# Start-up weight scaling for the QKV and gate matrices: statistic, engines and semaphores, plus nearby warm-up counts and step order

A Trainium2 kernel in raw Bass, reviewed for correctness before it was run.

## The reference

~~~python
import numpy as np
import jax
import jax.numpy as jnp
def _softmax(x, axis=-1):
    return jax.nn.softmax(x, axis=axis)
def _gelu(x):
    return jax.nn.gelu(x, approximate=True)
def _silu(x):
    return jax.nn.silu(x)
def _sigmoid(x):
    return jax.nn.sigmoid(x)
def _layernorm(x, axis=-1, eps=1e-05):
    m = jnp.mean(x, axis=axis, keepdims=True)
    v = jnp.var(x, axis=axis, keepdims=True)
    return (x - m) / jnp.sqrt(v + eps)
def _scatter_add(tgt, idx, src, axis=0):
    return tgt.at[idx].add(src)
def _segment_sum(src, seg, n):
    return jax.ops.segment_sum(src, seg, n)
kernel_name = 'mk_sandwich_d1_jaxref_r4_043234'
def setup_inputs(seed: int=0):
    np.random.seed(seed)
    _w = jnp.asarray
    def _L0_attn_setup():
        import jax, jax.numpy as jnp
        import numpy as np
        D_MODEL = 256
        N_HEADS = 32
        HEAD_DIM = D_MODEL // N_HEADS
        EPS = 1e-05
        key = jax.random.key(seed)
        ks = jax.random.split(key, 6)
        B, S = (2, 512)
        scale = 1.0 / np.sqrt(D_MODEL)
        return {'x': jax.random.normal(ks[0], (B, S, D_MODEL), dtype=jnp.float32), 'Wqkv_w': jax.random.normal(ks[1], (3 * D_MODEL, D_MODEL), dtype=jnp.float32) * scale, 'Wqkv_b': jax.random.normal(ks[2], (3 * D_MODEL,), dtype=jnp.float32) * 0.01, 'gn_w': jnp.ones((D_MODEL,), dtype=jnp.float32), 'gn_b': jnp.zeros((D_MODEL,), dtype=jnp.float32), 'out_w': jax.random.normal(ks[3], (D_MODEL, D_MODEL), dtype=jnp.float32) * scale, 'out_b': jax.random.normal(ks[4], (D_MODEL,), dtype=jnp.float32) * 0.01}
    _L0_attn_in = _L0_attn_setup()
    def _L0_ffn_setup():
        import jax, jax.numpy as jnp
        import numpy as np
        TOP_K = 2
        def _ffn(x, gw, uw, dw):
            return jax.nn.silu(x @ gw.T) * (x @ uw.T) @ dw.T
        key = jax.random.key(seed)
        ks = jax.random.split(key, 8)
        w = lambda k, shape: jax.random.normal(k, shape, jnp.float32) * 0.02
        return dict(x=jax.random.normal(ks[0], (4, 512, 256), jnp.float32), gate_w=w(ks[1], (8, 256)), expert_gate=w(ks[2], (8, 704, 256)), expert_up=w(ks[3], (8, 704, 256)), expert_down=w(ks[4], (8, 256, 704)), shared_gate=w(ks[5], (704, 256)), shared_up=w(ks[6], (704, 256)), shared_down=w(ks[7], (256, 704)))
    _L0_ffn_in = _L0_ffn_setup()
    _d = {'L0_attn_x': _L0_attn_in['x'], 'L0_attn_Wqkv_w': _L0_attn_in['Wqkv_w'], 'L0_attn_Wqkv_b': _L0_attn_in['Wqkv_b'], 'L0_attn_gn_w': _L0_attn_in['gn_w'], 'L0_attn_gn_b': _L0_attn_in['gn_b'], 'L0_attn_out_w': _L0_attn_in['out_w'], 'L0_attn_out_b': _L0_attn_in['out_b'], 'L0_ffn_gate_w': _L0_ffn_in['gate_w'], 'L0_ffn_expert_gate': _L0_ffn_in['expert_gate'], 'L0_ffn_expert_up': _L0_ffn_in['expert_up'], 'L0_ffn_expert_down': _L0_ffn_in['expert_down'], 'L0_ffn_shared_gate': _L0_ffn_in['shared_gate'], 'L0_ffn_shared_up': _L0_ffn_in['shared_up'], 'L0_ffn_shared_down': _L0_ffn_in['shared_down']}
    _x0 = _d['L0_attn_x']
    _d['L0_attn_x'] = jax.random.normal(jax.random.fold_in(jax.random.key(seed), 1), (8, 512, 256), dtype=_x0.dtype)
    del _x0
    return _d
def reference(L0_attn_x, L0_attn_Wqkv_w, L0_attn_Wqkv_b, L0_attn_gn_w, L0_attn_gn_b, L0_attn_out_w, L0_attn_out_b, L0_ffn_gate_w, L0_ffn_expert_gate, L0_ffn_expert_up, L0_ffn_expert_down, L0_ffn_shared_gate, L0_ffn_shared_up, L0_ffn_shared_down):
    def _L0_attn_ref(x, Wqkv_w, Wqkv_b, gn_w, gn_b, out_w, out_b):
        import jax, jax.numpy as jnp
        import numpy as np
        D_MODEL = 256
        N_HEADS = 32
        HEAD_DIM = D_MODEL // N_HEADS
        EPS = 1e-05
        B, S, Dm = x.shape
        H, Dh = (N_HEADS, HEAD_DIM)
        qkv = x @ Wqkv_w.T + Wqkv_b
        qkv = qkv.reshape(B, S, 3, H, Dh)
        q, k, v = (qkv[:, :, 0], qkv[:, :, 1], qkv[:, :, 2])
        a = jnp.einsum('bthd,bshd->bhts', q, k)
        ctx = jnp.einsum('bhts,bshd->bthd', a, v)
        g = ctx.transpose(0, 2, 3, 1)
        mean = g.mean(axis=(2, 3), keepdims=True)
        var = ((g - mean) ** 2).mean(axis=(2, 3), keepdims=True)
        gh = (g - mean) * jax.lax.rsqrt(var + EPS)
        gh = gh * gn_w.reshape(H, Dh, 1) + gn_b.reshape(H, Dh, 1)
        ctx = gh.transpose(0, 3, 1, 2).reshape(B, S, Dm)
        return ctx @ out_w.T + out_b
    def _L0_ffn_ref(x, gate_w, expert_gate, expert_up, expert_down, shared_gate, shared_up, shared_down):
        import jax, jax.numpy as jnp
        import numpy as np
        TOP_K = 2
        def _ffn(x, gw, uw, dw):
            return jax.nn.silu(x @ gw.T) * (x @ uw.T) @ dw.T
        B, S, H = x.shape
        xf = x.reshape(-1, H)
        T = xf.shape[0]
        E = expert_gate.shape[0]
        shared = _ffn(xf, shared_gate, shared_up, shared_down)
        logits = xf @ gate_w.T
        probs = jax.nn.softmax(logits, axis=-1)
        topw, topi = jax.lax.top_k(probs, TOP_K)
        topw = topw / (topw.sum(-1, keepdims=True) + 1e-20)
        comb = jnp.zeros((T, E), xf.dtype).at[jnp.arange(T)[:, None], topi].add(topw)
        def body(acc, ws):
            gw, uw, dw, wcol = ws
            return (acc + _ffn(xf, gw, uw, dw) * wcol[:, None], None)
        routed, _ = jax.lax.scan(body, jnp.zeros_like(xf), (expert_gate, expert_up, expert_down, comb.T))
        return (shared + routed).reshape(B, S, H)
    x = L0_attn_x
    x = x + _layernorm(_L0_attn_ref(_layernorm(x, axis=-1), L0_attn_Wqkv_w, L0_attn_Wqkv_b, L0_attn_gn_w, L0_attn_gn_b, L0_attn_out_w, L0_attn_out_b), axis=-1)
    x = x + _layernorm(_L0_ffn_ref(_layernorm(x, axis=-1), L0_ffn_gate_w, L0_ffn_expert_gate, L0_ffn_expert_up, L0_ffn_expert_down, L0_ffn_shared_gate, L0_ffn_shared_up, L0_ffn_shared_down), axis=-1)
    return x
_drawn_inputs = setup_inputs
def setup_inputs(seed=0):
    import zlib
    import numpy as np
    out = dict(_drawn_inputs(seed))
    spreads = {'L0_attn_gn_w': (1.0, 0.2), 'L0_attn_gn_b': (0.0, 0.1)}
    factors = {}
    for name, (base, spread) in spreads.items():
        noise = np.random.default_rng([zlib.crc32(name.encode()), seed]).standard_normal(out[name].shape)
        drawn = base * np.exp(spread * noise) if base else spread * noise
        out[name] = jnp.asarray(drawn.astype(out[name].dtype))
    for name, factor in factors.items():
        out[name] = (out[name] * factor).astype(out[name].dtype)
    return out
~~~

## The kernel before

This version passed the check below.

Parts that the change does not touch are left out, as marked.

~~~python
from contextlib import ExitStack
import concourse.bass as bass
from concourse import mybir
F32 = mybir.dt.float32
F16 = mybir.dt.float16
I32 = mybir.dt.int32
BF16 = mybir.dt.bfloat16
ALU = mybir.AluOpType
ACT = mybir.ActivationFunctionType
AX = mybir.AxisListType
P = 128
B, S, D = 8, 512, 256
HD = 8
TOK = B * S
NT = S // P
KD = D // P
E = 8
F = 704
FC = 6
GU = 2 * F
GJ = GU // P
TW = 256
TT = TW // P
NTILE = 2 * TOK // TW + E - 1
NCOL = NTILE * TT
NTB = TOK // P
EPS = 1e-5
X_SCALE = 2.0 ** 11
SLOT_GU = 2 * KD * GU
SLOT_DN = FC * 2 * D
NSLOT = E + 1
NPRE = 7
ORDER = [("ctx",), ("G", 0), ("ctx_out",), ("G", 1), ("channel_stats",), ("H", 0), ("group_mean",), ("G", 2), ("H", 1), ("D", 0),
         ("G", 3), ("ln1_stats",), ("H", 2), ("group_var",), ("H", 3), ("ln1_apply",), ("G", 4), ("ctx_norm",), ("D", 1), ("G", 5),
         ("D", 2), ("turn1",), ("out",), ("H", 4), ("turn1_out",), ("G", 6), ("q",), ("G", 7), ("prep_max", 0), ("H", 5), ("lno_stats",),
         ("H", 6), ("lno_apply",), ("D", 3), ("q_out",), ("G", 8), ("x2",), ("H", 7), ("D", 4), ("D", 5), ("kv", 0), ("H", 8),
         ("kv_out", 0), ("ln2_apply",), ("prep_max", 1), ("prep_max", 2), ("G", 9), ("kv", 1), ("rows2",), ("G", 10), ("H", 9),
         ("kv_out", 1), ("kv", 2), ("prep_diag",), ("kv_out", 2), ("H", 10), ("kv", 3), ("prep_spread",), ("kv_out", 3), ("prep_scale",),
         ("D", 6), ("G", 11), ("state",), ("H", 11), ("D", 7), ("state_out",), ("prep", 0), ("D", 8), ("prep", 1), ("prep", 2), ("D", 9),
         ("D", 10), ("prep", 3), ("D", 11), ("logits",), ("logits_out",)]
START = [(-1, "busy", 12), (-1, "ln1_stats"), (-1, "busy", 4), (-1, "ln1_apply"), (-1, "turn1"), (-1, "busy", 14), (-1, "turn1_out"), (-1, "q"), (-1, "q_out"), (-1, "kv", 0),
         (-1, "kv_out", 0), (0, "prep_max", 0), (-1, "kv", 1), (0, "prep_max", 1), (-1, "kv_out", 1), (-1, "kv", 2), (0, "prep_max", 2),
         (-1, "kv_out", 2), (-1, "kv", 3), (0, "prep_diag"), (-1, "kv_out", 3), (-1, "state"), (-1, "state_out"), (0, "ctx"),
         (0, "ctx_out"), (0, "prep_spread"), (0, "channel_stats"), (0, "busy", 9), (0, "ln1_stats"), (0, "group_mean"), (0, "busy", 9), (0, "group_var"),
         (0, "busy", 8), (0, "ln1_apply"), (0, "turn1"), (0, "ctx_norm"), (0, "prep_scale"), (0, "turn1_out"), (0, "prep", 0), (0, "prep", 1), (0, "out"),
         (0, "lno_stats"), (0, "q"), (0, "prep", 2), (0, "lno_apply"), (0, "q_out"), (0, "busy", 10), (0, "kv", 0), (0, "kv_out", 0), (0, "kv", 1),
         (0, "kv_out", 1), (0, "kv", 2), (0, "kv_out", 2), (0, "x2"), (0, "ln2_apply"), (0, "kv", 3), (0, "turn2"), (0, "kv_out", 3),
         (0, "state"), (0, "xhl"), (0, "state_out"), (0, "rows2"), (0, "logits"), (0, "prep", 3), (0, "logits_out")]
PE_FIRST, PE_SECOND = tuple(range(B)), (0, B - 1)
def turned_before(b, by_pe):
    n = sum(c < b for c in by_pe)
    return n, b - n
FIRST_HALF = ("ln1_stats", "ln1_apply", "turn1", "turn1_out", "q", "q_out", "kv", "kv_out", "state", "state_out")
LAST_ORDER = [("ctx",), ("G", 0), ("ctx_out",), ("G", 1), ("channel_stats",), ("H", 0), ("group_mean",), ("H", 1), ("G", 2), ("group_var",),
         ("G", 3), ("H", 2), ("G", 4), ("ctx_norm",), ("H", 3), ("H", 4), ("out",), ("route_probs", 0), ("G", 5), ("lno_stats",),
         ("D", 0), ("G", 6), ("H", 5), ("G", 7), ("D", 1), ("D", 2), ("lno_apply",), ("G", 8), ("route_top1", 0), ("D", 3), ("H", 6),
# ... lines 57 to 59 left out
TAIL = [("route_top1", 1), ("route_top2", 1), ("G", 0), ("H", 0), ("route_slots",), ("G", 1), ("G", 2), ("H", 1), ("D", 0), ("G", 3),
# ... lines 61 to 65 left out
LATE = {divmod(17 * (s - NPRE) + at, FC): (kind, s, part)
        for s in range(NPRE, NSLOT)
        for at, kind, part in ((0, "max", 0), (2, "max", 1), (4, "max", 2), (6, "diag", 0), (7, "spread", 0), (8, "scale", 0),
                               (9, "prep", 0), (11, "prep", 1), (13, "prep", 2), (15, "prep", 3))}
GROUP = 4
DONE = [min(GROUP * b + 11, NTILE) for b in range(B)]
CTX, GMEAN, GVAR, OUT, TURN1, QU, TURN2, STATE, LOGIT = 0, 2, 3, 4, 6, 8, 14, 16, 17
KV_USES = [10, 11, 12, 13]
BANK = {CTX: 0, CTX + 1: 1, GMEAN: 2, GVAR: 3, OUT: 0, OUT + 1: 1, TURN1: 2, TURN1 + 1: 3, QU: 2, QU + 1: 3,
        10: 0, 11: 1, 12: 2, 13: 3, TURN2: 0, TURN2 + 1: 1, STATE: 2, LOGIT: 3}
USES_FIRST = [TURN1, TURN1 + 1, QU, QU + 1] + KV_USES + [STATE]
USES_SECOND = [CTX, CTX + 1, GMEAN, GVAR, OUT, OUT + 1, TURN2, TURN2 + 1, LOGIT]
TERMS = [(k, hw, hx) for k in range(KD) for hw, hx in ((0, 0), (0, 1), (1, 0))]
USES = {"ctx": (CTX, CTX + 1), "group_mean": (GMEAN,), "group_var": (GVAR,), "out": (OUT, OUT + 1), "turn1": (TURN1, TURN1 + 1), "q": (QU, QU + 1),
        "turn2": (TURN2, TURN2 + 1), "state": (STATE,), "logits": (LOGIT,)}
PROGRAM = [(step[0], step[1:]) for step in START]
PROGRAM += [(b, step) for b in range(1, B - 1) for step in ORDER if b < NPRE or not step[0].startswith("prep")]
PROGRAM += [(B - 1, step) for step in LAST_ORDER]
BANK_USES = [(b, n) for b, step in PROGRAM if not (step[0] == "turn1" and b + 1 not in PE_FIRST or step[0] == "turn2" and b not in PE_SECOND) for n in ((KV_USES[step[1]],) if step[0] == "kv" else USES.get(step[0], ()))]
def build(nc, x_in, gu_in, dn_in, wqkv_in, wout_in, cols_in, out):
    xf = x_in.rearrange("b s d -> (b s) d")
    of = out.rearrange("b s d -> (b s) d")
    with ExitStack() as ctx:
        def sb(name, cols, dt=F32, parts=P):
            return ctx.enter_context(nc.sbuf_tensor(name, [parts, cols], dt))
        def sem(name):
            return ctx.enter_context(nc.semaphore(name))
        xn2_d = nc.dram_tensor("xn2_d", (TOK, D + E), F32, kind="Internal").ap()
        x2_d = nc.dram_tensor("x2_d", (TOK, D), F32, kind="Internal").ap()
        acc_d = nc.dram_tensor("acc_d", (TOK + TT * P, D), F32, kind="Internal").ap()
# ... lines 96 to 112 left out
        NB = 6
# ... lines 114 to 163 left out
        PART = ((0, NTB - NT), (NTB - NT, NTB))
        def part_of(a, n, per=E):
            return a[:, PART[n][0] * per:PART[n][1] * per]
        OHB, POOL_H = 4, 1
        OHG = NTB // OHB
        OHR = 4
        oh_lo = [(wdn[:, (E - 1) * SLOT_DN + n * 1024:(E - 1) * SLOT_DN + (n + 1) * 1024] if n < OHR - 1 else attw[:, 2048:2560].bitcast(F16)).rearrange(
            "p (m h c) -> p m h c", m=2, h=OHB) for n in range(OHR)]
        OHI = 2 * OHB * NCOL
        OHS = 5
# ... lines 174 to 187 left out
        ps = [ctx.enter_context(nc.psum_tensor(f"ps{i}", [P, 512], F32)) for i in range(8)]
# ... lines 189 to 215 left out
        link_v = sem("link_v")
        link_p = sem("link_p")
        rows1_hi = sem("rows1_hi")
        rows1_made = sem("rows1_made")
        x1_turned = sem("x1_turned")
        xq_hi = sem("xq_hi")
        xq_lo = sem("xq_lo")
        gate_loaded = sem("gate_loaded")
        gate_made = sem("gate_made")
        gmean_made = sem("gmean_made")
        gvar_made = sem("gvar_made")
        q_made = sem("q_made")
        kv_made = sem("kv_made")
        state_made = sem("state_made")
        ctx_made = sem("ctx_made")
        gstat_made = sem("gstat_made")
        ctxn_made = sem("ctxn_made")
        nmr_made = sem("nmr_made")
        nmr2_made = sem("nmr2_made")
        o_scaled = sem("o_scaled")
        rows2_hi = sem("rows2_hi")
        rows2_made = sem("rows2_made")
        x2_turned = sem("x2_turned")
        xhl_made = sem("xhl_made")
        hi_x_made = sem("hi_x_made")
        logits_made = sem("logits_made")
        mx_made = sem("mx_made")
        diag_half = sem("diag_half")
        diag_made = sem("diag_made")
        max_spread = sem("max_spread")
        max_read = sem("max_read")
        scale_made = sem("scale_made")
        prep_hi = sem("prep_hi")
        prep_lo = sem("prep_lo")
        gu_done = sem("gu_done")
        silu_made = sem("silu_made")
        h_made = sem("h_made")
        hi_made = sem("hi_made")
        lo_made = sem("lo_made")
        dn_done = sem("dn_done")
        y_made = sem("y_made")
        y_stored = sem("y_stored")
        rt_link = sem("rt_link")
# ... lines 259 to 324 left out
        READ = {LOGIT: (logits_made, 1, 1), STATE: (state_made, 1, 1), GMEAN: (gmean_made, 1, 1), GVAR: (gvar_made, 1, 1)}
# ... lines 326 to 347 left out
        NG = 4
        block = ctx.enter_context(nc.Block())
        @block.sync
        def _(sp):
            def load_x(b):
                sp.dma_start(xn, xf[bass.ds(b * S, S), :].rearrange("(t p) d -> p t d", p=P)).then_inc(x_loaded, 16)
            load_x(0)
            sp.dma_start(colg[:, 0:KD * E + 12], cols_in).then_inc(gate_loaded, 16)
            sp.dma_start(early, wqkv_in.rearrange("p (k c) -> p k c", k=KD)).then_inc(wqkv_staged, 16)
            sp.dma_start(attw[:, 1536:2048], wout_in).then_inc(setup_loaded, 16)
            def load_stage(s, gu, dn):
                sp.dma_start(gu, gu_in[s]).then_inc(stage_loaded, 16)
                sp.dma_start(dn, dn_in[s]).then_inc(stage_loaded, 16)
            def stage_slot(s):
                sp.wait_ge(prep_lo, s * NG)
                load_stage(s, stg_gu, stg_dn)
            def turn1(b):
                sp.wait_ge(rows1_made, turned_before(b, PE_FIRST)[1] + 1)
                use_done(sp, b - 2, KV_USES[NT - 1])
# ... lines 367 to 463 left out
        def _(pool):
            g = nc.gpsimd
            g.memset(ident[:, :], 0.0).then_inc(link_p, 1)
            g.memset(ones[:, :], 1.0).then_inc(link_p, 1)
            g.memset(upper[:, :], 1.0).then_inc(link_p, 1)
            g.memset(mask[:, :], 1.0).then_inc(link_p, 1)
            g.memset(mhalf[:, :], -0.5).then_inc(link_p, 1)
            g.memset(ones16[:, :], 1.0).then_inc(link_p, 1)
            g.iota(iota_i, pattern=[[1, P]], base=0, channel_multiplier=0).then_inc(link_p, 1)
            pool.wait_ge(link_p, 7)
            g.affine_select(out=ident[:, :], in_=ident[:, :], compare_op=ALU.not_equal, fill=1.0, base=0,
                            pattern=[[-1, P]], channel_multiplier=1).then_inc(const_made, 1)
            g.affine_select(out=upper[:, :], in_=upper[:, :], compare_op=ALU.is_gt, fill=0.0, base=0,
                            pattern=[[1, P]], channel_multiplier=-1).then_inc(const_made, 1)
            m3 = mask[:, :].rearrange("p (h c) -> p h c", c=HD)
            g.affine_select(out=m3, in_=m3, compare_op=ALU.is_ge, fill=0.0, base=0,
                            pattern=[[-HD, P // HD], [0, HD]], channel_multiplier=1).then_inc(link_p, 1)
            pool.wait_ge(link_p, 8)
            g.affine_select(out=m3, in_=m3, compare_op=ALU.is_ge, fill=0.0, base=HD - 1,
                            pattern=[[HD, P // HD], [0, HD]], channel_multiplier=-1).then_inc(const_made, 1)
            g.tensor_copy(iota16[:, :], iota_i).then_inc(const_made, 1)
            g.iota(lohi_i[:, 0:NTB], pattern=[[P, NTB]], base=0, channel_multiplier=1).then_inc(link_p, 1)
            g.iota(posi[:, 0:E], pattern=[[-1, E]], base=E, channel_multiplier=0).then_inc(link_p, 1)
            pool.wait_ge(link_p, 10)
            g.tensor_copy(tokf[:, :], lohi_i[:, 0:NTB]).then_inc(const_made, 1)
            g.tensor_copy(rev[:, :], posi[:, 0:E]).then_inc(const_made, 1)
            g.tensor_copy(row_i[:, 0:1], lohi_i[:, 0:1]).then_inc(const_made, 1)
            def root(n, b, cols):
                pool.wait_ge(ve_made[n], b + 1)
                g.tensor_tensor(rstd[n][:, 0:cols], ve[n][:, 0:cols], mhalf[:, 0:cols], ALU.pow).then_inc(rstd_made[n], 1)
            def make_pick():
                g.memset(pick_f, 1.0).then_inc(pick_link, 1)
# ... lines 496 to 550 left out
            def mid_root(b):
                pool.wait_ge(cmb_ve, b + 1)
                g.tensor_tensor(rstd[0][:, :], ve[0][:, :], mhalf[:, :], ALU.pow).then_inc(cmb_rstd, 1)
            gather_x(0, 0, True)
            gather_x(1, 1, True)
            pool.wait_ge(y_stored, 16 * (2 * B + 1))
            pool.wait_ge(spare_rows, 16)
# ... lines 558 to 565 left out
                    scatter(i)
                    if j == 0:
                        mid_root(b)
            for i in range(NTILE - 3, NTILE):
                scatter(i)
                if i == NTILE - 3:
                    mid_root(B - 2)
            for h in range(2):
                pool.wait_ge(cmb_ve, B + h)
                g.tensor_tensor(rstd[1 + h][:, 0:2], ve[1 + h][:, 0:2], mhalf[:, 0:2], ALU.pow).then_inc(cmb_rstd, 1)
        @block.scalar
        def _(act):
            a = nc.scalar
            act.sem_inc(y_made, 2 * TT)
            act.sem_inc(y_stored, 16)
            act.wait_ge(wqkv_staged, 16)
            act.wait_ge(wscale_made, 1)
            def weight_hi(lo, hi):
                a.activation(wqkvT[:, 0, :, lo:hi], early[:, :, lo:hi], ACT.Copy, scale=colv[:, 12:13]).then_inc(w_hi_made, 1)
            weight_hi(0, D)
            def gate_up(t, c, slot):
                q = t * FC + c
                act.wait_ge(gu_done, q + 1)
                passed(act)
                if c < FC - 1:
                    a.activation(silu[:, c % 2 * TW:(c % 2 + 1) * TW], gu_ps[c % 2][:, 0:TW], ACT.Silu,
                                 scale=scale_of(slot, 0)).then_inc(silu_made, 1)
                else:
                    a.activation(silu[64:P, TW:2 * TW], gu_ps[1][0:64, 0:TW], ACT.Silu,
                                 scale=scale_of(slot, 0, 0, 64)).then_inc(silu_made, 1)
            def hidden_hi(t, c):
                q = t * FC + c
# ... lines 598 to 628 left out
            def prep(s, n, gu, dn):
                act.wait_ge(scale_made, s + 1)
                wait(act, prep_lo, s * NG)
                a.activation(piece_of(s, 0, n), staged(gu, dn, n), ACT.Copy, scale=pw[:, 4 + n // KD:5 + n // KD]).then_inc(prep_hi, 1)
            def route_probs(n):
                act.wait_ge(diff_made, n + 1)
                a.activation(part_of(r_p, n), part_of(r_t, n), ACT.Exp).then_inc(exp_made, 1)
            for b, step in PROGRAM:
# ... lines 637 to 657 left out
                if kind == "kv_out":
                    t = step[1]
                    use_done(act, b, KV_USES[t])
                    if t >= 2:
                        wait(act, x2_made, b + 1)
                    a.activation(kv[:, t, :], att_bank(KV_USES[t])[:, :], ACT.Copy, scale=colv[:, 13:14]).then_inc(kv_made, 1)
                if kind == "ctx_out":
                    for m in range(KD):
# ... lines 666 to 746 left out
        def _(pe):
            te = nc.tensor
            pe.sem_inc(dn_done, FC)
            pe.wait_ge(const_made, 7)
            def gate_up(t, c, slot, x, x_sem, x_count):
                q = t * FC + c
# ... lines 753 to 756 left out
                for j, at in halves:
                    o = gu_ps[c % 2][:, at:at + TW]
                    for n, (k, hw, hx) in enumerate(TERMS):
                        ins = te.matmul(o, slot_gu(slot, hw, k, j), x(hx, k), start=(n == 0), stop=(n == len(TERMS) - 1))
                ins.then_inc(gu_done, 1)
            def down(t, u, c, slot, tiles_out=2):
# ... lines 763 to 766 left out
                for tt in range(TT):
# ... lines 768 to 770 left out
                    pairs = ((0, 0), (0, 1), (1, 0)) if c < FC - 1 else ((0, 0), (0, 1))
                    for n, (hh, hw) in enumerate(pairs):
                        ins = te.matmul(y_bank(u, tt), h(hh), slot_dn(slot, c, hw), start=(c == 0 and n == 0 and tt == 0),
                                        stop=(c == FC - 1 and n == 1 and tt == TT - 1))
                ins.then_inc(dn_done, 1)
            def ffn_step(kind, n, t0, b):
                t, c = t0 + n // FC, n % FC
                if kind == "G":
                    u = n // FC
                    if t == 0 and c == 0:
                        pe.wait_ge(prep_lo, NG)
                    gate_up(t, c, 0, lambda h, k: xhl_v[t // 2 % 2][:, h, k, u * TW:(u + 1) * TW], *x2_count(t // 2))
                elif kind == "D":
                    down(t, 0, c, 0)
            def spread(s):
                pe.wait_ge(diag_made, s + 2)
                wait(pe, max_read, s + 1)
                te.matmul(max_ps[:, 0:2 * P], ones16[:, :], diag[:, :], start=True, stop=True).then_inc(max_spread, 1)
            def turn(b, n, rows, made, count):
                pe.wait_ge(made, count)
                for k in range(KD):
                    bank_ready(pe, b, n + k)
                    for t in range(NT):
                        ins = te.transpose(att_bank(n + k)[:, t * P:(t + 1) * P], rows[:, t, k * P:(k + 1) * P], ident[:, :])
                    ins.then_inc(att_done, 1)
            def keep_busy(n):
                cols = ones16[:, :].rearrange("p (o m) -> p o m", o=1).to_broadcast([P, 4, P])
                for _ in range(n):
                    te.matmul(gu_ps[1][:, :].rearrange("p (o m) -> p o m", o=4), ones16[:, :], cols, start=True, stop=True)
            for b, step in PROGRAM:
                kind = step[0]
                if kind in "GDH":
                    ffn_step(kind, step[1], 2 * b - 2, b)
                if kind == "busy":
                    keep_busy(step[1])
                if kind == "ln1_stats" and b < 0:
                    spread(-1)
                if kind == "prep_spread":
                    spread(b)
                if kind == "kv" and b < 0 and step[1] == 0:
                    pe.wait_ge(bias_split, 1)
                    te.transpose(max_ps[0:3 * NB, 2 * P:3 * P], bias3, ident[:, :]).then_inc(bias_turned, 1)
                    pe.wait_ge(w_lo_made, 2)
                if kind == "turn1" and b + 1 in PE_FIRST:
                    turn(b, TURN1, xn, xn_made, b + 2)
                if kind == "q":
# ... lines 817 to 825 left out
                if kind == "kv":
# ... lines 827 to 830 left out
                    if b < 0 and t == 0:
                        pe.wait_ge(bias_made, 1)
                    te.matmul(att_bank(KV_USES[t])[:, :], ones16[:, :], bias_blocks[:, 0:4 * P], start=False, stop=True).then_inc(att_done, 1)
                if kind == "state":
                    pe.wait_ge(kv_made, NT * (b + 2))
# ... lines 836 to 841 left out
                if kind == "ctx":
                    pe.wait_ge(state_made, b + 1)
                    pe.wait_ge(q_made, KD * (b + 1))
                    for m in range(KD):
                        bank_ready(pe, b, CTX + m)
                        te.matmul(att_bank(CTX + m)[:, :], state[:, m * P:(m + 1) * P], qT[:, m, :], start=True, stop=True).then_inc(att_done, 1)
                if kind == "group_mean":
                    pe.wait_ge(gstat_made, 2 * b + 1)
                    bank_ready(pe, b, GMEAN)
                    te.matmul(att_bank(GMEAN)[:, 0:4], mask[:, :], gst[:, 0:4], start=True, stop=True).then_inc(att_done, 1)
                if kind == "group_var":
                    pe.wait_ge(gstat_made, 2 * b + 2)
                    bank_ready(pe, b, GVAR)
                    te.matmul(att_bank(GVAR)[:, 0:2], mask[:, :], gst[:, 8:10], start=True, stop=True).then_inc(att_done, 1)
                if kind == "out":
                    pe.wait_ge(ctxn_made, KD * (b + 1))
# ... lines 858 to 878 left out
            for step in TAIL:
# ... lines 880 to 882 left out
                if kind == "route_slots":
                    pe.wait_ge(m_made, 2)
                    x2_ready(pe, B - 1)
                    te.matmul(att_ps[0][:, 0:256], upper[:, :], r_m, start=True, stop=True)
                    te.matmul(att_ps[0][:, 256:512], ones[:, :], r_m, start=True, stop=True).then_inc(counted, 1)
                if kind == "route_order":
                    pe.wait_ge(order_made, 1)
                    te.matmul(att_ps[2][:, 0:NCOL], ones[:, :], picked, start=True, stop=True).then_inc(order_spread, 1)
                if kind == "invert":
                    for h in range(OHB):
                        j = OHB * step[1] + h
                        pe.wait_ge(onehot_made, step[1] + 1)
                        pe.wait_ge(onehot_lo_made, POOL_H * step[1] + max(1, h - (OHB - POOL_H) + 1))
                        for m in range(2):
                            ins = te.matmul(att_ps[1][:, 0:NCOL], oh_lo[step[1] % OHR][:, m, h, :], oh_hi[step[1]][:, m, h, :],
# ... lines 898 to 900 left out
            def routed(i, r, slot, before, later=None):
                t = 2 * B + i
                def gu(c):
                    kind, s, n = LATE.get((i, c), ("", 0, 0)) if isinstance(i, int) else ("", 0, 0)
                    if c == 0 and isinstance(i, int) and i < E:
                        pe.wait_ge(prep_lo, NG * (max(i + 1, NPRE - 1) + 1))
                    gate_up(t, c, slot, lambda h, k: xt16[:, r, h, k, :], xt_turned[r], 16 * (i + 2 - r))
                    if kind == "spread":
# ... lines 909 to 940 left out
                    s0, s1 = s1, routed(i + j, j % 2, s1, s0, later=lambda: expert_of(i + j + 1))
                pe.reg_mov(slot_before, s0)
                pe.reg_mov(slot_next, s1)
            s0 = pe.snap(slot_before, min_val=1, max_val=E)
            s1 = pe.snap(slot_next, min_val=1, max_val=E)
            for i in range(NTILE - 3, NTILE):
                last = i == NTILE - 1
                s0, s1 = s1, routed(i, i % 2, s1, s0, later=None if last else lambda: expert_of(i + 1))
            for c in (3, 4, 5):
                down(2 * B + NTILE - 1, 0, c, s0)
        @block.vector
        def _(dve):
            v = nc.vector
            dve.sem_inc(h_made, 2)
            dve.sem_inc(lo_made, 2)
            def weight_max():
                dve.wait_ge(wqkv_staged, 16)
                v.tensor_reduce(mx[:, 0:1], early, AX.XY, ALU.max, apply_absolute_value=True).then_inc(setup_link, 1)
                dve.wait_ge(gate_loaded, 16)
                v.tensor_reduce(mx[:, 1:2], gateT, AX.X, ALU.max, apply_absolute_value=True).then_inc(setup_link, 1)
                dve.wait_ge(const_made, 7)
                dve.wait_ge(setup_link, 2)
                v.tensor_scalar(diag[:, 0:P], ident[:, :], mx[:, 0:1], None, ALU.mult)
                v.tensor_scalar(diag[:, P:2 * P], ident[:, :], mx[:, 1:2], None, ALU.mult).then_inc(diag_made, 1)
            def weight_scale():
                dve.wait_ge(max_spread, 1)
                v.tensor_reduce(mxa[:, 0:2], max_ps[:, 0:2 * P].rearrange("p (a n) -> p a n", a=2), AX.X, ALU.max).then_inc(max_read, 1)
                dve.wait_ge(max_read, 1)
                v.tensor_scalar(pw[:, 0:2], mxa[:, 0:2], 2.0 ** -30, None, ALU.max).then_inc(setup_link, 1)
                dve.wait_ge(setup_link, 3)
                v.tensor_scalar(pw[:, 2:4].bitcast(I32), pw[:, 0:2].bitcast(I32), 0x7F800000, None, ALU.bitwise_and).then_inc(setup_link, 1)
                dve.wait_ge(setup_link, 4)
                v.reciprocal(pw[:, 0:2], pw[:, 2:4]).then_inc(setup_link, 1)
                dve.wait_ge(setup_link, 5)
                v.tensor_scalar(colv[:, 14:15], pw[:, 1:2], 2.0 ** 14, None, ALU.mult)
                v.tensor_scalar(colv[:, 15:16], pw[:, 3:4], 2.0 ** -14 / X_SCALE, None, ALU.mult)
                v.tensor_scalar(colv[:, 12:13], pw[:, 0:1], 2.0 ** 14, None, ALU.mult)
                v.tensor_scalar(colv[:, 13:14], pw[:, 2:3], 2.0 ** -14 / X_SCALE, None, ALU.mult).then_inc(wscale_made, 1)
                dve.wait_ge(wscale_made, 1)
            def split_bias():
                def bl(ins):
                    ins.then_inc(bias_link, 1)
                    bias_links[0] += 1
                    dve.wait_ge(bias_link, bias_links[0])
                bias_links = [0]
                parts = bias3.rearrange("p (c n) -> p c n", n=3)
                v.tensor_scalar(bias_rest[:, 0:4], colv[:, 6:10], colv[:, 12:13], X_SCALE, ALU.mult, ALU.mult)
                bl(v.tensor_copy(bias_rest[:, 4:6], colv[:, 10:12]))
                for n in range(3):
# ... lines 990 to 996 left out
            def spread_bias():
                dve.wait_ge(pick_made, 1)
                dve.wait_ge(bias_turned, 1)
                blocks = bias_blocks[0:3 * NB].rearrange("p (n m) -> p n m", n=NB)
                rows = max_ps[0:3 * NB, 2 * P:3 * P].rearrange("p (o m) -> p o m", o=1).to_broadcast([3 * NB, NB, P])
                v.tensor_tensor(blocks, rows, blocks, ALU.mult).then_inc(bias_made, 1)
            def weight_lo(n, lo, hi):
                dve.wait_ge(w_hi_made, n + 1)
                v.scalar_tensor_tensor(out=wqkvT[:, 1, :, lo:hi], in0=early[:, :, lo:hi], scalar=colv[:, 12:13], in1=wqkvT[:, 0, :, lo:hi],
                                       op0=ALU.mult, op1=ALU.subtract).then_inc(w_lo_made, 1)
            def gate_halves():
                v.tensor_scalar(gate16[:, 0:KD * E], gateT, colv[:, 14:15], None, ALU.mult).then_inc(gate_made, 1)
                dve.wait_ge(gate_made, 1)
                v.scalar_tensor_tensor(out=gate16[:, KD * E:], in0=gateT, scalar=colv[:, 14:15], in1=gate16[:, 0:KD * E],
                                       op0=ALU.mult, op1=ALU.subtract).then_inc(gate_made, 1)
                dve.wait_ge(setup_loaded, 16)
# ... lines 1013 to 1047 left out
            def ffn_step(kind, n, t0, slot):
                if kind == "H":
# ... lines 1050 to 1052 left out
                    if n == 2 * FC - 1:
                        hidden_lo(t0 + n // FC, n % FC)
            def prep_max(s, n, gu, dn):
                if s < E:
                    dve.wait_ge(stage_loaded, 32 * (s + 1))
                else:
                    dve.wait_ge(last_loaded, 32)
                part = staged(gu, dn, n) if n < KD else dn
                v.tensor_reduce(mx[:, n:n + 1], part, AX.X, ALU.max, apply_absolute_value=True).then_inc(mx_made, 1)
            def prep_diag(s):
                dve.wait_ge(mx_made, 3 * s + 3)
                dve.wait_ge(max_spread, s + 1)
                v.tensor_scalar(diag[:, 0:P], ident[:, :], mx[:, 0:1], None, ALU.mult).then_inc(diag_half, 1)
                v.tensor_scalar(diag[:, P:2 * P], ident[:, :], mx[:, 2:3], None, ALU.mult)
                dve.wait_ge(diag_half, s + 1)
                v.scalar_tensor_tensor(out=diag[:, 0:P], in0=ident[:, :], scalar=mx[:, 1:2], in1=diag[:, 0:P], op0=ALU.mult, op1=ALU.max).then_inc(diag_made, 1)
            def prep_scale(s, l2):
                dve.wait_ge(max_spread, s + 2)
                wait(dve, prep_lo, s * NG)
                v.tensor_reduce(mxa[:, 0:2], max_ps[:, 0:2 * P].rearrange("p (a n) -> p a n", a=2), AX.X, ALU.max).then_inc(max_read, 1)
                dve.wait_ge(max_read, s + 2)
                l2(v.tensor_scalar(pw[:, 0:2], mxa[:, 0:2], 2.0 ** -30, None, ALU.max))
                l2(v.tensor_scalar(pw[:, 2:4].bitcast(I32), pw[:, 0:2].bitcast(I32), 0x7F800000, None, ALU.bitwise_and))
# ... lines 1076 to 1079 left out
                l2(v.scalar_tensor_tensor(out=pw[:, 6:7], in0=pw[:, 2:3], scalar=pw[:, 2:3], in1=pw[:, 3:4], op0=ALU.mult, op1=ALU.mult))
                v.tensor_scalar(scale_of(s, 2), pw[:, 6:7], 2.0 ** -11, None, ALU.mult).then_inc(scale_made, 1)
            def prep(s, n, gu, dn):
                dve.wait_ge(prep_hi, s * NG + n + 1)
# ... lines 1084 to 1096 left out
            def route(kind, n):
# ... lines 1098 to 1102 left out
                def first_of(dst, top):
                    rl(v.tensor_reduce(top, te8(pr), AX.X, ALU.max))
                    rl(v.tensor_tensor(te8(xx), te8(pr), by_tile(top), ALU.is_equal))
                    rl(v.tensor_tensor(te8(xx), te8(xx), rev_b, ALU.mult))
                    rl(v.tensor_reduce(mr, te8(xx), AX.X, ALU.max))
                    rl(v.tensor_tensor(te8(dst), rev_b, by_tile(mr), ALU.is_equal))
                if kind == "route_probs":
                    dve.wait_ge(logits_made, B - 1 + n)
                    rl(v.tensor_reduce(ms, te8(lg), AX.X, ALU.max))
                    v.tensor_tensor(te8(df), te8(lg), by_tile(ms), ALU.subtract).then_inc(diff_made, 1)
                if kind == "route_top1":
                    dve.wait_ge(exp_made, n + 1)
                    rl(v.tensor_reduce(ms, te8(pr), AX.X, ALU.add))
                    rl(v.reciprocal(mr, ms))
                    rl(v.tensor_tensor(te8(pr), te8(pr), by_tile(mr), ALU.mult))
                    first_of(o1, m1)
                if kind == "route_top2":
# ... lines 1120 to 1123 left out
                    rl(v.tensor_scalar(ms, ms, 1e-20, None, ALU.add))
                    rl(v.reciprocal(mr, ms))
                    v.tensor_tensor(w1, m1, mr, ALU.mult)
                    rl(v.tensor_tensor(w2, m2, mr, ALU.mult))
                    v.tensor_tensor(te8(df), te8(o1), by_tile(w1), ALU.mult)
                    rl(v.tensor_tensor(te8(cc), te8(o2), by_tile(w2), ALU.mult))
                    v.tensor_tensor(df, df, cc, ALU.add).then_inc(comb_made, 1)
                    if n == 0:
                        v.tensor_scalar(tokf[:, 0:NTB // 2], tokf[:, 0:NTB // 2], -float(TOK // 2), None, ALU.add)
                        v.tensor_scalar(tokf[:, NTB // 2:], tokf[:, NTB // 2:], 1.0 - TOK // 2, None, ALU.add)
                        rl(v.memset(one8, 1.0))
            g3 = gst[:, 0:8].rearrange("p (w m s) -> p w m s", w=2, s=2)
            for b, step in PROGRAM:
                kind = step[0]
                if kind in "GDH":
                    ffn_step(kind, step[1], 2 * b - 2, 0)
                if kind == "ln1_stats":
                    dve.wait_ge(x_loaded, 16 * (b + 2))
                    stats(lambda t: xn[:, t, :], b, LN1)
                    if b < 0:
                        weight_max()
                if kind == "ln1_apply":
                    dve.wait_ge(rstd_made[LN1], b + 2)
                    normalise(xn, LN1).then_inc(xn_made, 1)
                    if b < 0:
                        weight_scale()
                        weight_lo(0, 0, D)
                if kind == "turn1" and b + 1 not in PE_FIRST:
                    dve.wait_ge(rows1_hi, turned_before(b + 1, PE_FIRST)[1] + 1)
                    v.scalar_tensor_tensor(out=rows1[:, :, 1, :], in0=xn, scalar=X_SCALE, in1=rows1[:, :, 0, :], op0=ALU.mult, op1=ALU.subtract).then_inc(rows1_made, 1)
                if kind == "turn1_out" and b + 1 in PE_FIRST:
                    for k in range(KD):
                        dve.wait_ge(xq_hi, KD * turned_before(b + 1, PE_FIRST)[0] + k + 1)
                        v.scalar_tensor_tensor(out=xq[:, 1, k, :], in0=att_bank(TURN1 + k)[:, :], scalar=X_SCALE, in1=xq[:, 0, k, :],
                                               op0=ALU.mult, op1=ALU.subtract).then_inc(xq_lo, 1)
                    if b < 0:
                        weight_lo(1, D, 3 * D)
                        split_bias()
                if kind == "state_out":
                    use_done(dve, b, STATE)
                    for m in range(KD):
                        ins = v.tensor_tensor(state[:, m * P:(m + 1) * P], att_bank(STATE)[:, m * P:(m + 1) * P], mask[:, :], ALU.mult)
                    ins.then_inc(state_made, 1)
                if kind.startswith("route"):
                    route(kind, step[1])
                if kind == "prep_max":
                    prep_max(b, step[1], stg_gu, stg_dn)
                    if b == 0 and step[1] == 0:
                        spread_bias()
                        gate_halves()
                if kind == "prep_diag":
                    prep_diag(b)
                if kind == "prep_scale":
                    prep_scale(b, lambda ins: linked(ins))
                if kind == "prep":
                    prep(b, step[1], stg_gu, stg_dn)
                if kind == "channel_stats":
                    dve.wait_ge(ctx_made, KD * (b + 1))
                    for m in range(KD):
                        ins = v.bn_stats(st6[GN][:, 6 * m:6 * m + 6], qT[:, m, :])
                    linked(ins)
                    for m in range(KD):
                        ins = v.bn_aggr(gst[:, 2 * m:2 * m + 2], st6[GN][:, 6 * m:6 * m + 6])
                    ins.then_inc(gstat_made, 1)
                if kind == "group_mean":
                    use_done(dve, b, GMEAN)
# ... lines 1190 to 1234 left out
            for step in TAIL:
# ... lines 1236 to 1257 left out
                if kind == "route_order":
# ... lines 1259 to 1274 left out
                    v.tensor_scalar(picked[:, 0:NTILE], ident[:, 0:NTILE], order[:, 4:5], None, ALU.mult)
                    v.tensor_scalar(picked[:, NTILE:NCOL], ident[:, 0:NTILE], order[:, 5:6], None, ALU.mult).then_inc(order_made, 1)
                if kind == "route_table":
                    dve.wait_ge(order_spread, 1)
# ... lines 1279 to 1460 left out
def kernel(**inputs):
# ... lines 1462 to 1466 left out
    for name, a in _laid_out(inputs).items():
        a = _np.ascontiguousarray(a)
        arrays[f"in_{name}"] = a
        args.append(nc.dram_tensor(f"in_{name}", a.shape, mybir.dt.from_np(a.dtype), kind="ExternalInput").ap())
    args.append(nc.dram_tensor("out_x", (B, S, D), F32, kind="ExternalOutput").ap())
# ... lines 1472 to 1475 left out
~~~

## The change

The power-of-two scales that bring the QKV and gate weights into fp16 range are now derived from each matrix's root sum of squares rather than its largest magnitude. ScalarE, idle at the start, squares the weights with an accumulator output. One fp32 matmul against `ones` totals the partitions, and VectorE takes an exponent-only square root with integer operations. This takes two large reductions and two diagonal builds off VectorE's opening path, so fewer filler matmuls are needed. `spread_bias` and `gate_halves` now run ahead of the first `prep_max`, so the K/V matmul that waits for the bias is released sooner.

~~~diff
--- before.py
+++ after.py
@@ -37,9 +37,9 @@
          ("kv_out", 0), ("ln2_apply",), ("prep_max", 1), ("prep_max", 2), ("G", 9), ("kv", 1), ("rows2",), ("G", 10), ("H", 9),
          ("kv_out", 1), ("kv", 2), ("prep_diag",), ("kv_out", 2), ("H", 10), ("kv", 3), ("prep_spread",), ("kv_out", 3), ("prep_scale",),
          ("D", 6), ("G", 11), ("state",), ("H", 11), ("D", 7), ("state_out",), ("prep", 0), ("D", 8), ("prep", 1), ("prep", 2), ("D", 9),
          ("D", 10), ("prep", 3), ("D", 11), ("logits",), ("logits_out",)]
-START = [(-1, "busy", 12), (-1, "ln1_stats"), (-1, "busy", 4), (-1, "ln1_apply"), (-1, "turn1"), (-1, "busy", 14), (-1, "turn1_out"), (-1, "q"), (-1, "q_out"), (-1, "kv", 0),
+START = [(-1, "busy", 9), (-1, "ln1_stats"), (-1, "busy", 2), (-1, "ln1_apply"), (-1, "turn1"), (-1, "busy", 8), (-1, "turn1_out"), (-1, "q"), (-1, "q_out"), (-1, "kv", 0),
          (-1, "kv_out", 0), (0, "prep_max", 0), (-1, "kv", 1), (0, "prep_max", 1), (-1, "kv_out", 1), (-1, "kv", 2), (0, "prep_max", 2),
          (-1, "kv_out", 2), (-1, "kv", 3), (0, "prep_diag"), (-1, "kv_out", 3), (-1, "state"), (-1, "state_out"), (0, "ctx"),
          (0, "ctx_out"), (0, "prep_spread"), (0, "channel_stats"), (0, "busy", 9), (0, "ln1_stats"), (0, "group_mean"), (0, "busy", 9), (0, "group_var"),
          (0, "busy", 8), (0, "ln1_apply"), (0, "turn1"), (0, "ctx_norm"), (0, "prep_scale"), (0, "turn1_out"), (0, "prep", 0), (0, "prep", 1), (0, "out"),
@@ -239,8 +239,9 @@
         xhl_made = sem("xhl_made")
         hi_x_made = sem("hi_x_made")
         logits_made = sem("logits_made")
         mx_made = sem("mx_made")
+        squares_summed = sem("squares_summed")
         diag_half = sem("diag_half")
         diag_made = sem("diag_made")
         max_spread = sem("max_spread")
         max_read = sem("max_read")
@@ -577,9 +578,15 @@
         def _(act):
             a = nc.scalar
             act.sem_inc(y_made, 2 * TT)
             act.sem_inc(y_stored, 16)
+            junk = wdn[:, (E - 1) * SLOT_DN:E * SLOT_DN].bitcast(BF16)
+            act.wait_ge(link_p, 7)
+            a.activation(junk[:, 2048:2049], mhalf[:, 0:1], ACT.Square)
             act.wait_ge(wqkv_staged, 16)
+            a.activation(junk[:, 0:KD * 3 * D], early.rearrange("p k c -> p (k c)"), ACT.Square, accum_out=mx[:, 0:1]).then_inc(squares_summed, 1)
+            act.wait_ge(gate_loaded, 16)
+            a.activation(junk[:, KD * 3 * D:KD * 3 * D + KD * E], gateT, ACT.Square, accum_out=mx[:, 1:2]).then_inc(squares_summed, 1)
             act.wait_ge(wscale_made, 1)
             def weight_hi(lo, hi):
                 a.activation(wqkvT[:, 0, :, lo:hi], early[:, :, lo:hi], ACT.Copy, scale=colv[:, 12:13]).then_inc(w_hi_made, 1)
             weight_hi(0, D)
@@ -782,9 +789,13 @@
                     gate_up(t, c, 0, lambda h, k: xhl_v[t // 2 % 2][:, h, k, u * TW:(u + 1) * TW], *x2_count(t // 2))
                 elif kind == "D":
                     down(t, 0, c, 0)
             def spread(s):
-                pe.wait_ge(diag_made, s + 2)
+                if s < 0:
+                    pe.wait_ge(squares_summed, 2)
+                    te.matmul(max_ps[:, 0:2], ones[:, :], mx[:, 0:2], start=True, stop=True).then_inc(max_spread, 1)
+                    return
+                pe.wait_ge(diag_made, s + 1)
                 wait(pe, max_read, s + 1)
                 te.matmul(max_ps[:, 0:2 * P], ones16[:, :], diag[:, :], start=True, stop=True).then_inc(max_spread, 1)
             def turn(b, n, rows, made, count):
                 pe.wait_ge(made, count)
@@ -952,27 +963,21 @@
         def _(dve):
             v = nc.vector
             dve.sem_inc(h_made, 2)
             dve.sem_inc(lo_made, 2)
-            def weight_max():
-                dve.wait_ge(wqkv_staged, 16)
-                v.tensor_reduce(mx[:, 0:1], early, AX.XY, ALU.max, apply_absolute_value=True).then_inc(setup_link, 1)
-                dve.wait_ge(gate_loaded, 16)
-                v.tensor_reduce(mx[:, 1:2], gateT, AX.X, ALU.max, apply_absolute_value=True).then_inc(setup_link, 1)
-                dve.wait_ge(const_made, 7)
-                dve.wait_ge(setup_link, 2)
-                v.tensor_scalar(diag[:, 0:P], ident[:, :], mx[:, 0:1], None, ALU.mult)
-                v.tensor_scalar(diag[:, P:2 * P], ident[:, :], mx[:, 1:2], None, ALU.mult).then_inc(diag_made, 1)
             def weight_scale():
                 dve.wait_ge(max_spread, 1)
-                v.tensor_reduce(mxa[:, 0:2], max_ps[:, 0:2 * P].rearrange("p (a n) -> p a n", a=2), AX.X, ALU.max).then_inc(max_read, 1)
+                v.tensor_scalar(pw[:, 0:2], max_ps[:, 0:2], 2.0 ** -60, None, ALU.max).then_inc(max_read, 1)
                 dve.wait_ge(max_read, 1)
-                v.tensor_scalar(pw[:, 0:2], mxa[:, 0:2], 2.0 ** -30, None, ALU.max).then_inc(setup_link, 1)
+                root = pw[:, 2:4].bitcast(I32)
+                v.tensor_scalar(root, pw[:, 0:2].bitcast(I32), 1, None, ALU.logical_shift_right).then_inc(setup_link, 1)
+                dve.wait_ge(setup_link, 1)
+                v.tensor_scalar(root, root, 127 << 22, None, ALU.add).then_inc(setup_link, 1)
+                dve.wait_ge(setup_link, 2)
+                v.tensor_scalar(root, root, 0x7F800000, None, ALU.bitwise_and).then_inc(setup_link, 1)
                 dve.wait_ge(setup_link, 3)
-                v.tensor_scalar(pw[:, 2:4].bitcast(I32), pw[:, 0:2].bitcast(I32), 0x7F800000, None, ALU.bitwise_and).then_inc(setup_link, 1)
+                v.reciprocal(pw[:, 0:2], pw[:, 2:4]).then_inc(setup_link, 1)
                 dve.wait_ge(setup_link, 4)
-                v.reciprocal(pw[:, 0:2], pw[:, 2:4]).then_inc(setup_link, 1)
-                dve.wait_ge(setup_link, 5)
                 v.tensor_scalar(colv[:, 14:15], pw[:, 1:2], 2.0 ** 14, None, ALU.mult)
                 v.tensor_scalar(colv[:, 15:16], pw[:, 3:4], 2.0 ** -14 / X_SCALE, None, ALU.mult)
                 v.tensor_scalar(colv[:, 12:13], pw[:, 0:1], 2.0 ** 14, None, ALU.mult)
                 v.tensor_scalar(colv[:, 13:14], pw[:, 2:3], 2.0 ** -14 / X_SCALE, None, ALU.mult).then_inc(wscale_made, 1)
@@ -1140,9 +1145,9 @@
                 if kind == "ln1_stats":
                     dve.wait_ge(x_loaded, 16 * (b + 2))
                     stats(lambda t: xn[:, t, :], b, LN1)
                     if b < 0:
-                        weight_max()
+                        dve.wait_ge(const_made, 7)
                 if kind == "ln1_apply":
                     dve.wait_ge(rstd_made[LN1], b + 2)
                     normalise(xn, LN1).then_inc(xn_made, 1)
                     if b < 0:
@@ -1166,12 +1171,12 @@
                     ins.then_inc(state_made, 1)
                 if kind.startswith("route"):
                     route(kind, step[1])
                 if kind == "prep_max":
-                    prep_max(b, step[1], stg_gu, stg_dn)
                     if b == 0 and step[1] == 0:
                         spread_bias()
                         gate_halves()
+                    prep_max(b, step[1], stg_gu, stg_dn)
                 if kind == "prep_diag":
                     prep_diag(b)
                 if kind == "prep_scale":
                     prep_scale(b, lambda ins: linked(ins))
~~~

## The check

The check is the build for the chip, then a run in the instruction-level simulator with its race detector on. The run must end, and the outputs must be finite and agree with the reference within bounds. The ways it can end:

A. it passes
B. a data race: two accesses to the same memory (SBUF, PSUM or DRAM) that nothing orders, a PSUM bank conflict among them
C. a semaphore race: a wait that different increments can meet, or an increment or clear that is not ordered with a wait and can change what the wait sees
D. deadlock or hang: instructions wait on each other for ever, whether the build finds the cycle, the simulator stops, or the run times out
E. NaN or inf turns up in an output or on the way
F. wrong values: finite, but they differ from the reference by more than the check allows
G. a read of memory that was never written or still holds another tile's data, or an access out of bounds
H. the build refuses the kernel: no space, an operand or instruction that the hardware rules do not allow, or a check of the builder such as low-precision accumulation
I. the chip stops the program with an error

## The review, before the run

**Scratch `junk` (slot 7 of `wdn`).** This is the place that deserves the least trust, because the aliases of `early`, `pick_f` and `iota_i` are not shown. ScalarE writes columns 0:1536, 1536:1552 and 2048. These are disjoint and lie inside SLOT_DN = 6·2·256 = 3072. Slot 7 is prepared only by `LATE`, and before that it holds `oh_lo`. The squares are ordered before those writers through `squares_summed`, PE, `max_spread` and DVE. The first dummy write has no increment, but later ScalarE increments cover it. A race remains possible only if a start-up scratch buffer also sits in slot 7.

**`mx`.** ScalarE writes columns 0 and 1, and each write carries `.then_inc(squares_summed, 1)`. PE reads them after `pe.wait_ge(squares_summed, 2)`. `prep_max(0, ...)` overwrites column 0 only after DVE has passed `dve.wait_ge(max_spread, 1)` in `weight_scale`, so both the PE read and the ScalarE writes are finished.

**Counts.**
- `diag_made`: the old extra increment is gone, and `spread(s)` now waits for `s + 1`. `prep_diag(0)` gives 1 and `prep_diag(8)` gives 9, which matches.
- `max_spread`: `spread(-1)` gives 1 and `spread(0)` gives 2. `prep_diag(0)` waits for 1 and `prep_scale(0)` waits for 2.
- `max_read`: `weight_scale` gives 1, `spread(0)` waits for 1, and `prep_scale(0)` waits for 2 after its own increment.
- `setup_link`: shift 1, add 2, and 3, reciprocal 4, with a matching wait after each. The total drops from 5 to 4, so a hidden later user would hang; none is visible.
- `link_p >= 7` on ScalarE: Pool itself waits for 7 before the eighth increment, so only the first seven can meet it. `mhalf` is among them.

**Waits removed from VectorE.** It no longer waits for `wqkv_staged` or `gate_loaded` directly. ScalarE waits for both before its second increment, and DVE inherits that through `max_spread` before it reads `early`, `gateT` or `colv`. `const_made` is still waited for explicitly.

**PSUM.** The matmul writes `max_ps[:, 0:2]` with `start=True`, and DVE reads exactly those columns. The bias transpose in the same bank comes after `bias_split`, which follows DVE's read. `spread(0)` waits for `max_read`, and PE has already waited for `bias_made`. The shorter `busy` runs carry no semaphore.

**Reordering at `prep_max`.** `spread_bias` needs `pick_made` and `bias_turned`; `gate_halves` needs `setup_loaded`. None of these depends on `mx_made`, so no cycle appears. PE's wait for `bias_made` is met sooner.

**Operands.** `ones` is used elsewhere as an fp32 operand and is ready through `const_made` 7. An fp32 matmul with two columns already exists for GVAR. Flattening `early` needs its rows to be contiguous. The accumulator output is taken to overwrite `mx`, not to add to it.

**Numerics.** For 768·256 weights of variance 1/256, the total is about 768 = 0x44400000. Shifted right by one it is 68·2^23 in round terms. Adding `127 << 22` gives about 131.75·2^23, and the mask leaves 2^4, the floor power of √768 = 27.7.

The Trainium skill's VectorE page states that integer operands pass through fp32. The add can therefore round by about 64, which is harmless because only the exponent is kept. The constant is 127·2^22, exact in fp32.

Every |w| is at most the norm, which is under twice the power (the approximate root's exponent is exact). Scaled values stay at or below 2^15, inside fp16. Typical QKV weights scale to about 64, so the low half is near 0.016, well above fp16's smallest step. Gate weights scale to about 655. The inverse scales come from the same power, so they cancel. The scaled bias is smaller than before. The bf16 rounding of `junk` is unused.

A 0.78, B 0.06, C 0.01, D 0.04, E 0.02, F 0.03, G 0.02, H 0.04, I 0.00

Forecast: A

## The result

The version passed the check. It also gave the right result on a Trainium2 chip.

## Which parts matter

Each of these was run through the same check:

- the change without its part at lines 581 to 786 (from `act.wait_ge(wqkv_staged, 16)`) of the kernel before: deadlocked ("DeadlockException: Deadlock detected! / simulate(): machine quiescent with 73 timeline(s) still parked — deadlock: /   core 0 I-1094: parked on SemWait { wait: SyncWait { sync_type: semaphore, id: 106, ant_name: Some("wscale_made"), wait_mode: sem_ge_imm, wait_value: Some(1), wait_reg: None }, receive_overhead_ns: 8 }")
- the change without its part at lines 956 to 974 (from `def weight_max():`) of the kernel before: read memory that it had not written, or went out of bounds ("RuntimeError: Attempt to read data for psum tensor ps7 (id: 8) accessed memory that's partially uninitialized")

## Why

The change replaces one hand-off between engines with another. It holds because the producer, the total, the reader and the counts were all moved together.

**The statistic.** ScalarE writes `mx[:, 0:1]` after its wait for `wqkv_staged` and `mx[:, 1:2]` after its wait for `gate_loaded`, each with `.then_inc(squares_summed, 1)`. PE waits with `pe.wait_ge(squares_summed, 2)` before its matmul reads `mx`. DVE first overwrites `mx` in `prep_max(0, ...)`, which comes after `dve.wait_ge(max_spread, 1)` in `weight_scale`. A PE wait for 1 would leave the gate column and the `gate_loaded` wait outside the order (not run).

**Moving producer and waiter together.** The first run with a part left out restores the old wait in `spread`, `diag_made >= 1` for `s = -1`, and drops the `squares_summed` path.
- On PE, `spread(-1)` stands at the early `ln1_stats` step.
- On DVE, `weight_max` is no longer called. `weight_scale` comes in `ln1_apply`, and `prep_diag(0)` comes only later.
- So PE waits for an increment from `prep_diag(0)`, while DVE, earlier in its order, waits in `weight_scale` for PE's `max_spread`. A wait on `wscale_made` for 1 then stays parked, as the message shows; ScalarE's `act.wait_ge(wscale_made, 1)` fits it. Only one of the 73 parked timelines is printed, so the other two waits are read from the code.

**Column widths.** The new matmul fills `max_ps[:, 0:2]`, and the new first read in `weight_scale` takes exactly `max_ps[:, 0:2]`. The second run keeps the old `weight_scale`, which reduces `max_ps[:, 0:2 * P]` behind the two-column write. It ended with "partially uninitialized" on ps7. That `max_ps` is ps7 is inferred. `prep_scale` still reads 256 columns, safely, because `spread(0)` writes all 256 first.

**Counts.** With the start-up increment of `diag_made` gone, `spread(s)` waits for `s + 1`: `prep_diag(0)` gives 1 and `prep_diag(8)` gives 9. Leaving `s + 2` for `s >= 0` would park `spread(0)` at 2 against a count of 1 (not run). `max_spread` and `max_read` keep their old totals. `setup_link` runs 1 to 4 with a matching wait after each of the four steps; the readers of the last follow `dve.wait_ge(setup_link, 4)`. ScalarE's wait on `link_p` for 7 can be met only by the first seven increments, because Pool waits for 7 before making the eighth.

**Data no longer waited for directly.** In the lines shown, DVE reads `early`, `gateT` and the loaded columns of `colv` without its own `wqkv_staged` or `gate_loaded` wait. The chain is ScalarE's waits, `squares_summed`, PE, then `max_spread`.

**Numbers.** Half the bit pattern plus `127 << 22` has the exponent floor(E/2), for even and odd E alike. If rounding in the add carried into the exponent, the power would only double, and the scaled weights would shrink. The bound of 2^15 stands, and both scales come from the same power.

**Not settled.** What else shares slot 7 of `wdn` with `junk` at start-up is in lines left out. The pass shows no conflict there, not the reason. No run isolates the move of `spread_bias` and `gate_halves`, the warm-up counts or the first dummy ACTIVATE. Whether the change is faster is not shown.

## On a chip

The version gave the right result on a Trainium2 chip, so the accumulator output and the integer square root gave usable scales there on the data that was run. One right run does not exclude an ordering fault that shows only at other timings; for the visible hand-offs that rests on the semaphore chain in the code, and for whatever may share the bytes of `junk` at start-up on nothing shown beyond the passes. The effect of fewer `busy` matmuls on speed is also open: the Trainium skill's page "TensorE: Matmul & The Clock Gate" ties the PE clock to recent activity, and no timing was shown.

## The review in hindsight

The forecast was right. The deciding steps were the count of `diag_made` ("`spread(s)` now waits for `s + 1`"), the chain from `squares_summed` through `max_spread`, and the remark that DVE "reads exactly those columns". Both runs with a part left out failed on these couplings: one deadlocked when the old wait met the missing producer, the other read PSUM columns that the two-column matmul had not written.

The place named as deserving the least trust, `junk` in slot 7, raised no fault, and the code shown could not close it. The review said so and kept a small chance for a race.

One step was looser than it sounds. It called the root's exponent exact and, just before, allowed the add to round by about 64. A rounding carry just below a power of two could raise the exponent by one. The bound survives because a larger power only makes the scaled weights smaller, but the review did not say that.

## What to carry to other kernels

When a statistic moves to another engine, list everything that hung on the old route, including the producer's increment, each later wait that counted it, and the width of the region the reader takes. In the runs above, restoring the old wait without its producer deadlocked, and keeping the old wide read behind a narrower write read unwritten PSUM. Where a direct wait on a load is removed, write out the chain of waits that replaces it, and check that each load joins the chain before the increment the reader relies on.
